# A change to a kernel

A Trainium2 kernel in raw Bass. Each change is traced through the code before it is run; then its result is given, and at the end why.

## The inputs

From the reference program:

~~~python
kernel_name = 'mk_conv_preact_d2_conv_nhwc1024_r4_2fc4df'
~~~

The reference program's inputs, by name, type and shape:

~~~text
x: float32 [4, 16, 16, 256]
L0_conv_w_in: float32 [8, 16]
L0_conv_w_qk: float32 [256, 128]
L0_conv_w_out: float32 [16, 8]
L0_conv_rel_bias: float32 [32, 8]
L1_conv_w_qkv: float32 [768, 256]
L1_conv_w_out: float32 [256, 256]
~~~

## The kernel

This version passes the check below. Parts that the changes do not touch are left out, as marked.

~~~python
import math
from contextlib import ExitStack
import numpy as np
import concourse.bass as bass
from concourse import mybir
F32 = mybir.dt.float32
F32R = mybir.dt.float32r
ALU = mybir.AluOpType
ACT = mybir.ActivationFunctionType
AX = mybir.AxisListType
P = 128
BATCH, HEIGHT, WIDTH, CH = 4, 16, 16, 256
TOK = HEIGHT * WIDTH
TT = TOK // P
CT = CH // P
HD = 16
HA = 8
HB = 16
CHUNK = 4 * WIDTH
NCH = TOK // CHUNK
GRP = 32
GC = CH // GRP
EPS = 1e-5
SCALE = HD ** -0.5
LOWEST = float(np.finfo(np.float32).min)
NBUCKET = 32
MAXDIST = 32
UNITS = 2 * BATCH
BLK = 8
BW = 512
TOEP = CH + P
NDIAG = 512
C_ID, C_GRP, C_SUB, C_HEAD, C_QUAD, C_HALF, C_PAIR, C_LOW = (0, P, 2 * P) + tuple(2 * P + HD + n for n in (0, 8, 12, 14, 18))
C_END = C_LOW + 1
# ... lines 35 to 52 left out
def build(nc, x, w_in, w_qk, w_outa, rel_bias, w_qkv, w_outb, consts, buckets, out):
    with ExitStack() as ctx:
        def sb(name, shape, dt=F32):
            return ctx.enter_context(nc.sbuf_tensor(name, shape, dt))
# ... lines 57 to 68 stand in the diff
        avg = sb("avg", [P, P])
        con = sb("con", [P, C_END])
        minus = sb("minus", [P, P], F32R)
        rb = sb("rb", [NBUCKET, HA])
        Km = sb("Km", [P, 2, 4, TOK], F32R)
        Tk = sb("Tk", [P, HA, TOEP])
        win = sb("win", [HA, HEIGHT])
        wouta = sb("wouta", [HEIGHT, HA])
        WinK = sb("WinK", [P, TT, P])
        WoutK = sb("WoutK", [P, TT, P])
        WQh, WQl, WKh, WKl = (sb(n, [P, 2, P], F32R) for n in ("WQh", "WQl", "WKh", "WKl"))
# ... lines 80 to 85 stand in the diff
        QF = sb("QF", [P, 2, CH])
        KF = sb("KF", [P, 2, CH])
        Qst = sb("Qst", [P, 2, 2, CH], F32R)
# ... lines 89 to 92 left out
        VA = sb("VA", [P, 3, 2, HA, 32])
# ... lines 94 to 102 left out
        mhalf = sb("mhalf", [P, CT])
# ... lines 104 to 113 left out
        PT = sb("PT", [P, BLK, BW])
# ... lines 115 to 117 left out
        wins = PT[0:HA, 6, 0:HEIGHT * WIDTH].rearrange("h (c f) -> h c f", c=HEIGHT)
        woutas = PT[0:HEIGHT, 6, CH:CH + HA * HD].rearrange("c (h f) -> c h f", h=HA)
        wqk = PT[:, 7, 0:2 * P].rearrange("p (a c) -> p a c", a=2)
        hot, diag = PT[0:NBUCKET, 4, :], PT[0:HA, 5, :]
# ... lines 122 to 126 left out
        ON = sb("ON", [P, 2, 2, P])
        OT = sb("OT", [P, 2, 2, P])
        Y = sb("Y", [P, 2, CH])
        bank = [ctx.enter_context(nc.psum_tensor(f"bank{n}", [P, BW], F32)) for n in range(8)]
        S_BANK, Z_BANK, O_BANK, F_BANK, G_BANK = 0, 2, 4, 6, 7
        rows = nc.dram_tensor("bias_rows", (HA, NDIAG), F32, kind="Internal").ap()
        x_in = [sem(f"x_in{b}") for b in range(BATCH)]
        con_in, hot_in, rb_in, win_in, wouta_in = (sem(n) for n in ("con_in", "hot_in", "rb_in", "win_in", "wouta_in"))
        wqk_in, wqkv_in, woutb_in = sem("wqk_in"), sem("wqkv_in"), sem("woutb_in")
        rows_out = sem("rows_out")
        TPARTS = 4
        toep_in = [sem(f"toep_in{n}") for n in range(TPARTS)]
        y_out = [sem(f"y_out{half}") for half in range(2)]
        fills, dve_fills = sem("fills"), sem("dve_fills")
        rounded = sem("rounded")
# ... lines 142 to 154 stand in the diff
        xt_done, gm_done, gv_done, xt_ready, xf_ready, xl_ready = (sem(n) for n in ("xt_done", "gm_done", "gv_done", "xt_ready", "xf_ready", "xl_ready"))
        agg_ready, mom_ready, gve_ready, grs_ready, gnb_ready = (sem(n) for n in ("agg_ready", "mom_ready", "gve_ready", "grs_ready", "gnb_ready"))
        stat_step = sem("stat_step")
        s_done, max_ready, da_ready, d_ready = (sem(n) for n in ("s_done", "max_ready", "da_ready", "d_ready"))
        km_ready, qk_ready = sem("km_ready"), sem("qk_ready")
        zb_ready, qm_ready = sem("zb_ready"), sem("qm_ready")
        z_done, p_ready, pv_done, os_ready = sem("z_done"), sem("p_ready"), sem("pv_done"), sem("os_ready")
        t1_done, rc_ready, on_ready, t2_done, ot_ready, f_done = (sem(n) for n in ("t1_done", "rc_ready", "on_ready", "t2_done", "ot_ready", "f_done"))
        res_ready = sem("res_ready")
# ... lines 164 to 168 left out
        def grouped(t, b):
            return t[:, b].rearrange("p t (g c) -> p t g c", c=GC)
        def spread(t, b):
            return t[:, b].unsqueeze(1).unsqueeze(3).to_broadcast([P, TT, GRP, GC])
# ... lines 173 to 176 left out
        IN_A, IN_B = range(BATCH), range(BATCH, UNITS)
        XR_A, Q_A, K_A, V_A = -8, -6, -4, -2
# ... lines 179 to 181 left out
        def units_a(units):
            return [i for i in units if i in IN_A]
        def units_b(units):
            return [i for i in units if i in IN_B]
        def due(t, when, units):
            i, rest = divmod(t - when, BLK)
            return [i] if rest == 0 and i in units else []
        AHEAD = 2
        GROUPS = [(0, 1), (1, 2), (2, BATCH)]
        SUM_BANK = [O_BANK + 1, O_BANK, O_BANK + 1]
# ... lines 192 to 199 stand in the diff
            sp.dma_start(rows, diag).then_inc(rows_out, 16)
            sp.wait_ge(rows_out, 16)
            for n in range(TPARTS):
                h0, h1 = n * HA // TPARTS, (n + 1) * HA // TPARTS
                sp.dma_start(Tk[:, h0:h1, :], bass.AP(rows.tensor, h0 * NDIAG, [[1, P], [NDIAG, h1 - h0], [1, TOEP]])).then_inc(toep_in[n], 16)
            sp.dma_start(wqkv, w_qkv.rearrange("(a p) c -> p a c", p=P)).then_inc(wqkv_in, 16)
            sp.dma_start(woutb, w_outb.rearrange("(a p) c -> p a c", p=P)).then_inc(woutb_in, 16)
            for i in range(BATCH, UNITS):
                for cp in range(2):
                    n = halves(i - 1) + cp + 1
                    sp.wait_ge(res_ready, n)
                    sp.dma_start(out[i - BATCH, cp * P:(cp + 1) * P, :], Y[:, cp]).then_inc(y_out[cp], 16)
            for half in range(2):
                sp.wait_ge(y_out[half], 16 * BATCH)
        @block.gpsimd
        def _(pool):
            pool.wait_ge(win_in, 16)
            nc.gpsimd.tensor_copy(wins, win[:].unsqueeze(2).to_broadcast([HA, HEIGHT, WIDTH])).then_inc(spread_ready, 1)
            pool.wait_ge(wouta_in, 16)
# ... lines 219 to 239 stand in the diff
                if idx >= DRING:
                    pool.wait_ge(z_done, idx - DRING + 1)
                nc.gpsimd.tensor_tensor(D[:, idx % DRING, 0:CH].rearrange("p (h q) -> p h q", h=2),
                                        con[:, C_ID:C_ID + P].unsqueeze(1).to_broadcast([P, 2, P]),
                                        NM[:, i % 2, 2 * u:2 * u + 2].unsqueeze(2).to_broadcast([P, 2, P]), op=ALU.mult).then_inc(da_ready, 1)
            def high_and_low(i):
# ... lines 246 to 248 left out
                nc.gpsimd.tensor_tensor(Qst[:, i % 2], QF[:], QH[:].bitcast(F32), op=ALU.add).then_inc(q_ready, 1)
            def low_keys(i):
                pool.wait_ge(kh_ready, i + 1)
                nc.gpsimd.tensor_tensor(KL[:, i % 2], KF[:], KH[:, i % 2].bitcast(F32), op=ALU.subtract).then_inc(k_ready, 1)
            def head_queries(i, u):
                b, idx = i - BATCH, (i - BATCH) * BLK + u
# ... lines 255 to 259 left out
                nc.gpsimd.tensor_tensor(
# ... lines 261 to 263 left out
                    op=ALU.mult).then_inc(qk_ready, 1)
            def scale_b(b):
# ... lines 266 to 268 left out
                nc.gpsimd.tensor_tensor(grs[:], gve[:], mhalf[:], op=ALU.pow).then_inc(grs_ready, 1)
            def window_values(b, ahead):
# ... lines 271 to 277 left out
                nc.gpsimd.tensor_copy(VB[0:CHUNK, n, 0, :, 0:HD], VB[0:CHUNK, n, 1, :, 0:HD]).then_inc(vx_ready, 1)
                pool.wait_ge(vx_ready, 3 * b + 1)
                nc.gpsimd.tensor_copy(VB[0:CHUNK, n, 2, :, 0:HD], VB[0:CHUNK, n, 3, :, 0:HD]).then_inc(vx_ready, 1)
                pool.wait_ge(vx_ready, 3 * b + 2)
                nc.gpsimd.tensor_copy(VB[CHUNK:, n, 2, :, 0:HD], VB[CHUNK:, n, 1, :, 0:HD]).then_inc(vx_ready, 1)
# ... lines 283 to 297 stand in the diff
                    low_keys(i)
                for i in due(t, GV_B, IN_B):
                    scale_b(i - BATCH)
                for i in due(t, V_B + 2, IN_B):
                    window_values(i - BATCH, ahead)
# ... lines 303 to 317 stand in the diff
                nc.tensor.matmul(bank[Z_BANK + 1][0:HA, :], rb[:], hot, start=True, stop=True).then_inc(diag_done, 1)
            def query_key_weights():
                pe.wait_ge(con_in, 16)
                pe.wait_ge(wqk_in, 16)
                for a in range(2):
                    last = nc.tensor.transpose(bank[S_BANK][:, a * P:(a + 1) * P], wqk[:, a, :], ident)
                last.then_inc(wqk_done, 1)
            def moments(g, which, ready, done):
                b0, b1 = GROUPS[g]
                pe.wait_ge(ready, g + 1)
# ... lines 328 to 336 stand in the diff
                    if is_a(i - 1):
                        pe.wait_ge(k_ready if i == 1 else kh_ready, i)
                    else:
                        pe.wait_ge(kh_ready, i)
            def project_a(i, step):
# ... lines 342 to 358 stand in the diff
                    for n, (w, v) in enumerate(((WQh, XRh), (WQl, XRh), (WQh, XRl))):
                        if v is XRl:
                            pe.wait_ge(xrl_ready, i + 1)
# ... lines 362 to 365 left out
                if step == 2:
                    for n, (w, v) in enumerate(((WKh, XRh), (WKl, XRh), (WKh, XRl))):
                        for t in range(2):
                            last = nc.tensor.matmul(f[:, t * CH:(t + 1) * CH], w[:, t, :], v[:],
                                                    start=(n + t == 0), stop=(n == 2), skip_group_check=True)
                    last.then_inc(k_done, 1)
# ... lines 372 to 380 stand in the diff
                f, m = bank[F_BANK], bank[G_BANK]
                if step == 0:
                    pe.wait_ge(res_ready, b + 1)
                    wait_bank_f(i)
                    for k in range(CT):
                        for t in range(TT):
                            last = nc.tensor.transpose(f[:, k * TOK + t * P:k * TOK + (t + 1) * P],
                                                       X1[:, b, t, k * P:(k + 1) * P], ident)
                    last.then_inc(xt_done, 1)
                if step == 1:
                    pe.wait_ge(agg_ready, b + 1)
                    pe.wait_ge(v_ready, v_total(i - 1))
                    nc.tensor.matmul(m[:, 0:CT], con[:, C_GRP:C_GRP + P], agg[:, :, 0], start=True, stop=True).then_inc(gm_done, 1)
                if step == 2:
                    pe.wait_ge(mom_ready, b + 1)
                    nc.tensor.matmul(m[:, 4:4 + CT], con[:, C_GRP:C_GRP + P], mom[:], start=True, stop=True).then_inc(gv_done, 1)
                if step in (3, 4):
# ... lines 398 to 404 left out
                    for n, (w, v) in enumerate(((WTh, XTh), (WTl, XTh), (WTh, XTl))):
                        if step == 3 and v is XTl:
                            pe.wait_ge(xl_ready, b + 1)
                        for g in range(2):
                            for k in range(CT):
                                col = (step - 3) * CH + g * P
# ... lines 411 to 413 left out
                if step == 5:
# ... lines 415 to 421 left out
                    last.then_inc(v_done, 1)
# ... lines 423 to 461 left out
            def scores(i, u):
                idx = i * BLK + u
# ... lines 464 to 466 left out
                        pe.wait_ge(kh_ready, i + 1)
                if idx >= 2:
                    pe.wait_ge(max_ready, idx - 1)
# ... lines 470 to 475 stand in the diff
                    pe.wait_ge(d_ready, idx - BATCH * BLK + 1)
                if u == 0:
                    pe.wait_ge(k_ready if is_a(i) else kh_ready, i + 1)
                if idx >= 2:
                    pe.wait_ge(p_ready, idx - 1)
                (shifted_a if is_a(i) else shifted_b)(i, u).then_inc(z_done, 1)
            def values(i, half):
                o = bank[O_BANK + half]
                pe.wait_ge(p_ready, i * BLK + 4 * (half + 1))
                if half == 0:
                    if is_a(i):
                        pe.wait_ge(v_ready, v_total(i))
                        if i == 0:
                            pe.wait_ge(fills, 1)
                    else:
# ... lines 491 to 497 stand in the diff
                    else:
                        pe.wait_ge(ot_ready, halves(i - 1))
                if is_a(i):
# ... lines 501 to 505 left out
                else:
                    for j in range(4):
                        for c2 in range(2):
                            for hh in range(4):
                                h = 4 * j + hh
                                col = j * P + c2 * CHUNK
# ... lines 512 to 516 left out
            def finish(i, half, step):
                n = halves(i - 1) + (half if not is_a(i) else 0) if i else 0
                o = bank[O_BANK + half]
                if step == 0:
                    if is_a(i):
                        pe.wait_ge(os_ready, 2 * (i + 1))
                        for nt in range(2):
                            for q in range(2):
                                col = (2 * nt + q) * P
# ... lines 526 to 531 left out
                if step == 1:
                    pe.wait_ge(on_ready, n + 1)
                    t2 = o
                    for k in range(2):
                        src = ON[:, k, 0, :] if is_a(i) else ON[:, half, k, :]
                        last = nc.tensor.transpose(t2[:, k * P:(k + 1) * P], src, ident)
                    last.then_inc(t2_done, 1)
                if step == 2:
                    pe.wait_ge(ot_ready, n + 1)
                    if is_a(i):
                        for t in range(TT):
                            last = nc.tensor.matmul(bank[O_BANK + 1][:, t * CH:(t + 1) * CH], WoutK[:, t, :],
                                                    OT[:, 0, :, :].rearrange("p a b -> p (a b)"), start=True, stop=True)
                    else:
                        for g in range(2):
                            last = nc.tensor.matmul(o[:, 0:CH], OT[:, half, g, :], WoT[:, g, :], start=(g == 0), stop=(g == 1))
                    last.then_inc(f_done, 1)
# ... lines 549 to 555 stand in the diff
                    pe.wait_ge(woutb_in, 16)
                for m in range(4):
                    if n < 3:
                        src = wqkv[:, 2 * n + m % 2, (m // 2) * P:(m // 2 + 1) * P]
                    else:
                        src = woutb[:, m % 2, (m // 2) * P:(m // 2 + 1) * P]
                    last = nc.tensor.transpose(bank[O_BANK][:, m * P:(m + 1) * P], src, ident)
# ... lines 563 to 574 stand in the diff
            moments(1, 1, part2_ready, var_done)
            pe.wait_ge(rounded, 1)
            for t in range(STEPS):
                if t < UNITS * BLK:
                    scores(t // BLK, t % BLK)
                if 0 <= t - LAG < UNITS * BLK:
# ... lines 581 to 587 stand in the diff
                for step, when in enumerate((XR_A, Q_A, K_A, V_A)):
                    for i in due(t, when, IN_A[1:]):
                        project_a(i, step)
                for step, when in enumerate((XT_B, GM_B, GV_B, Q_B, K_B, V_B)):
                    for i in due(t, when, IN_B):
                        project_b(i, step)
                for units, pv, *steps in FINISH:
                    for half in range(2):
                        for step, when in enumerate(steps):
                            for i in due(t, when[half], units_b(units)):
                                finish(i, half, step)
                    for step, when in enumerate(steps):
                        for i in due(t, when[1], units_a(units)):
                            finish(i, 0, step)
                    for half in range(2):
                        for i in due(t, pv[half], units):
                            values(i, half)
        @block.vector
        def _(dve):
            V = nc.vector
            V.memset(avg[:], 1.0 / (TOK * GC)).then_inc(dve_fills, 1)
# ... lines 609 to 616 stand in the diff
                if step == 0:
                    for b in range(b0, b1):
                        dve.wait_ge(x_in[b], 16)
                    part_sums(g, X, 0, part_ready)
                if step == 1:
                    dve.wait_ge(mean_done, g + 1)
                    if g == 0:
                        mean = m[:, 0:GRP].unsqueeze(1).unsqueeze(3).to_broadcast([P, TT, GRP, GC])
                        V.tensor_tensor(grouped(Xc, 0), grouped(X, 0), mean, op=ALU.subtract).then_inc(cent_ready, 1)
                    else:
                        V.tensor_copy(Mu[:, b0:b1].rearrange("p b g -> p (b g)"), m[:, 0:(b1 - b0) * GRP]).then_inc(mu_ready, 1)
# ... lines 628 to 664 stand in the diff
                    if which == 0:
                        dve.wait_ge(qh_ready, i + 1)
                        V.tensor_tensor(Qst[:, i % 2].rearrange("p t n -> p (t n)"), f[:],
                                        QH[:].rearrange("p t n -> p (t n)").bitcast(F32), op=ALU.add).then_inc(q_ready, 1)
                    else:
                        dve.wait_ge(kh_ready, i + 1)
                        V.tensor_tensor(KL[:, i % 2].rearrange("p t n -> p (t n)"), f[:],
                                        KH[:, i % 2].rearrange("p t n -> p (t n)").bitcast(F32), op=ALU.subtract).then_inc(k_ready, 1)
# ... lines 673 to 682 left out
            def low_weights(n):
                dve.wait_ge(wb_ready, n + 1)
                src = bank[O_BANK][:].rearrange("p (k r) -> p k r", k=2)
                V.tensor_tensor(WTl[:, :, n * CH:(n + 1) * CH], src, WTh[:, :, n * CH:(n + 1) * CH].bitcast(F32),
                                op=ALU.subtract).then_inc(wl_ready, 1)
            def low_x(b):
                dve.wait_ge(xf_ready, b + 1)
                if b:
                    dve.wait_ge(v_done, BATCH + b)
                V.tensor_tensor(XTl[:], XT[:], XTh[:].bitcast(F32), op=ALU.subtract).then_inc(xl_ready, 1)
            def value_rows(i):
                f = bank[G_BANK]
                dve.wait_ge(v_done, i + 1)
                if is_a(i):
                    if i >= 3:
                        dve.wait_ge(pv_done, 2 * (i - 2))
                    V.tensor_copy(VA[:, i % 3, :, :, 0:HD], f[:, 0:2 * P].rearrange("p (m h d) -> p m h d", m=2, d=HD)).then_inc(v_ready, 1)
                else:
                    b = i - BATCH
                    if b == 0:
                        dve.wait_ge(fills, 8)
# ... lines 704 to 706 left out
                    for t in range(TT):
                        V.tensor_copy(VB[:, b % 2, 2 * t + 1, :, 0:HD],
                                      f[:, t * CH:(t + 1) * CH].rearrange("p (h d) -> p h d", d=HD)).then_inc(v_ready, 1)
            def norm_b(b, step):
                m = bank[G_BANK]
                c0 = 4 * b
                if step == 0:
                    dve.wait_ge(xt_done, b + 1)
                    for k in range(CT):
                        V.bn_stats(bst[:, k, :], bank[F_BANK][:, k * TOK:(k + 1) * TOK]).then_inc(stat_step, 1)
# ... lines 717 to 722 left out
                if step == 1:
                    dve.wait_ge(gm_done, b + 1)
                    dve.wait_ge(agg_ready, b + 1)
                    V.tensor_tensor(dev[:], agg[:, :, 0], m[:, 0:CT], op=ALU.subtract).then_inc(stat_step, 1)
# ... lines 727 to 731 left out
                if step == 2:
                    dve.wait_ge(gv_done, b + 1)
                    V.tensor_scalar(gve[:], m[:, 4:4 + CT], EPS, None, ALU.add).then_inc(gve_ready, 1)
                if step == 3:
                    dve.wait_ge(grs_ready, b + 1)
                    V.scalar_tensor_tensor(gnb[:], gm[:], -1.0, grs[:], ALU.mult, ALU.mult).then_inc(gnb_ready, 1)
            def block_max(i, u):
# ... lines 739 to 744 left out
                if is_a(i):
                    if i == 0:
                        dve.wait_ge(toep_in[u * TPARTS // HA], 16)
# ... lines 748 to 752 left out
                else:
                    V.tensor_reduce(NM[:, i % 2, 4 * u:4 * u + 4], s[:].rearrange("p (h m) -> p h m", h=4), AX.X, ALU.max).then_inc(max_ready, 1)
            def diagonal(i, u):
                idx = i * BLK + u
                n = 4
                dve.wait_ge(max_ready, idx + 1)
                dve.wait_ge(z_done, idx - DRING + 1)
                V.tensor_tensor(D[:, idx % DRING, 0:n * P].rearrange("p (h q) -> p h q", h=n),
                                con[:, C_ID:C_ID + P].unsqueeze(1).to_broadcast([P, n, P]),
                                NM[:, i % 2, n * u:n * u + n].unsqueeze(2).to_broadcast([P, n, P]), op=ALU.mult).then_inc(d_ready, 1)
            def biased(i, u):
# ... lines 764 to 767 left out
                V.tensor_tensor(z, z, strip, op=ALU.add).then_inc(zb_ready, 1)
            def divide(i, half):
# ... lines 770 to 772 left out
                V.reciprocal(RC[:, half, :], o[:].rearrange("p (a z) -> p a z", z=32)[:, :, HD]).then_inc(rc_ready, 1)
                dve.wait_ge(rc_ready, n + 1)
                if is_a(i):
                    V.tensor_tensor(ON[:, :, 0, :].rearrange("p n (h d) -> p n h d", d=HD),
                                    o[:].rearrange("p (n h z) -> p n h z", n=2, z=32)[:, :, :, 0:HD],
                                    RC[:, half, :].rearrange("p (n h) -> p n h", n=2).unsqueeze(3).to_broadcast([P, 2, HA, HD]),
                                    op=ALU.mult).then_inc(on_ready, 1)
                else:
                    V.tensor_tensor(ON[:, half].rearrange("p g (h d) -> p (g h) d", d=HD),
                                    o[:].rearrange("p (h z) -> p h z", z=32)[:, :, 0:HD],
                                    RC[:, half, :].unsqueeze(2).to_broadcast([P, HB, HD]), op=ALU.mult).then_inc(on_ready, 1)
            def residual(i, half):
                n = (halves(i - 1) if i else 0) + (0 if is_a(i) else half)
                o = bank[O_BANK + 1] if is_a(i) else bank[O_BANK + half]
                dve.wait_ge(f_done, n + 1)
                if is_a(i):
                    V.tensor_tensor(X1[:, i].rearrange("p t c -> p (t c)"), o[:], X[:, i].rearrange("p t c -> p (t c)"),
                                    op=ALU.add).then_inc(res_ready, 1)
                else:
                    b = i - BATCH
                    if b:
# ... lines 794 to 813 stand in the diff
            for t in range(STEPS):
                ahead = t - LAG + AHEAD
                if BATCH * BLK <= ahead < UNITS * BLK:
                    diagonal(ahead // BLK, ahead % BLK)
                if t < UNITS * BLK:
                    block_max(t // BLK, t % BLK)
# ... lines 820 to 834 stand in the diff
                    low_x(i - BATCH)
                if t in (4, 5, 7):
                    low_weights((4, 5, 7).index(t))
                for i in due(t, Q_B + 1, IN_B):
                    queries_keys(i, 0)
                for units, pv, t1, t2, out_step in FINISH:
                    for half in range(2):
                        for i in due(t, t1[half], units_b(units)):
                            divide(i, half)
                        for i in due(t, out_step[half] + 1, units_b(units)):
                            residual(i, half)
                    for i in due(t, t1[1], units_a(units)):
                        divide(i, 0)
                    for i in due(t, out_step[1] + 1, units_a(units)):
                        residual(i, 0)
# ... lines 850 to 859 stand in the diff
                if b == 0:
                    act.wait_ge(cent_ready, 1)
# ... lines 862 to 872 stand in the diff
                dst = WTh[:, :, n * CH:(n + 1) * CH] if n < 3 else WoT[:]
                A.activation(dst, src, ACT.Copy).then_inc(wb_ready, 1)
            def projected(i, which):
# ... lines 876 to 885 stand in the diff
                            act.wait_ge(q_ready, i)
                        last = A.activation(QH[:].rearrange("p t n -> p (t n)"), f[:], ACT.Copy, scale=con[:, C_LOW:C_LOW + 1])
                        if i:
                            last = A.activation(QF[:].rearrange("p t n -> p (t n)"), f[:], ACT.Copy)
                        last.then_inc(qh_ready, 1)
                    if which == 2:
# ... lines 892 to 899 left out
                else:
                    b = i - BATCH
                    if which == 0:
                        act.wait_ge(gnb_ready, b + 1)
                        if b:
                            act.wait_ge(v_done, i)
                        for dst, ready in ((XTh, xt_ready), (XT, xf_ready)):
                            for k in range(CT):
                                last = A.activation(dst[:, k, :], f[:, k * TOK:(k + 1) * TOK], ACT.Identity,
                                                    bias=gnb[:, k:k + 1], scale=grs[:, k:k + 1])
                            last.then_inc(ready, 1)
                    if which == 1:
# ... lines 912 to 914 left out
                        A.activation(Qn[:, b % 2].rearrange("p g n -> p (g n)"), f[:], ACT.Copy).then_inc(qh_ready, 1)
                    if which == 2:
# ... lines 917 to 919 left out
                        src = f[:].rearrange("p (g n) -> p g n", g=2)
# ... lines 921 to 924 left out
            def head_queries(i, u):
                idx = i * BLK + u
                if u == 0:
                    act.wait_ge(q_ready, i + 1)
                if idx >= MRING:
                    act.wait_ge(z_done, idx - MRING + 1)
                A.activation(QM[:, idx % MRING, :], Qst[:, i % 2, u // 4, :].bitcast(F32), ACT.Copy,
                             scale=con[:, C_PAIR + u % 4:C_PAIR + u % 4 + 1]).then_inc(qm_ready, 1)
            def head_keys(i, g):
# ... lines 934 to 937 left out
                for a in range(4):
                    last = A.activation(Km[:, g, a, :], Kf[:, b % 3, g, CHUNK:CHUNK + TOK], ACT.Copy,
                                        scale=con[:, C_QUAD + a:C_QUAD + a + 1])
                last.then_inc(km_ready, 1)
            def probabilities(i, u):
# ... lines 943 to 948 left out
                A.activation(PT[:, u, :], bank[Z_BANK + u % 2][:], ACT.Exp, scale=SCALE).then_inc(p_ready, 1)
            def unnormalised(i, half):
# ... lines 951 to 954 left out
                A.activation(OS[:, half, 0:w], bank[O_BANK + half][:, 0:w], ACT.Copy).then_inc(os_ready, 1)
            def normalised(i, half):
                n = (halves(i - 1) if i else 0) + (0 if is_a(i) else half)
                t2 = bank[O_BANK + half]
                act.wait_ge(t2_done, n + 1)
                if i:
# ... lines 961 to 980 stand in the diff
                    probabilities((t - LAG) // BLK, (t - LAG) % BLK)
                ahead = t + AHEAD
                if ahead < BATCH * BLK:
                    head_queries(ahead // BLK, ahead % BLK)
                for step, when in enumerate((XR_A, Q_A, K_A)):
                    for i in due(t, when, IN_A[1:]):
                        projected(i, step)
                for step, when in enumerate((GV_B + 1, Q_B, K_B)):
                    for i in due(t, when, IN_B):
# ... lines 990 to 1002 left out
def kernel(x, L0_conv_w_in, L0_conv_w_qk, L0_conv_w_out, L0_conv_rel_bias, L1_conv_w_qkv, L1_conv_w_out):
# ... lines 1004 to 1006 left out
    consts, buckets = shape_constants()
# ... lines 1008 to 1018 left out
~~~

## The check

Each version is built for the chip and then run in the instruction-level simulator with its race detector on. The run must end, and the outputs must be finite and agree with the reference within bounds. A version can fail by a data race, a semaphore race, a deadlock, NaN or inf, wrong values, a read of memory that it has not written, or a refusal by the build. The simulator fills memory that was never written with NaN and refuses most reads of bytes that still belong to an earlier tile.

## Change 1, to the kernel above

~~~diff
--- before.py
+++ after.py
@@ -57,12 +57,13 @@
         def sem(name):
             return ctx.enter_context(nc.semaphore(name))
         X = sb("X", [P, BATCH, TT, CH])
-        Xn = sb("Xn", [P, BATCH, TT, CH])
+        Sq = sb("Sq", [P, BATCH, TT, CH])
         X1 = sb("X1", [P, BATCH, TT, CH])
-        Xc, Sq = X1, Xn
-        Part = sb("Part", [P, 2, BATCH, TT, GRP])
+        Xc = X1
+        Part = sb("Part", [P, 2, BATCH, GRP])
         Mu = sb("Mu", [P, BATCH, GRP])
-        Sd = sb("Sd", [P, BATCH, GRP])
+        Sd = sb("Sd", [P, GRP])
+        vpe = sb("vpe", [P, BATCH, GRP])
         Rs = sb("Rs", [P, BATCH, GRP])
         eps = sb("eps", [P, 1])
         warm = sb("warm", [P, 2])
@@ -80,6 +81,7 @@
         WTh = sb("WTh", [P, CT, 3 * CH], F32R)
         WTl = sb("WTl", [P, CT, 3 * CH], F32R)
         WoT = sb("WoT", [P, 2, CH])
+        XF = sb("XF", [P, CH])
         XRh = sb("XRh", [P, CH], F32R)
         XRl = sb("XRl", [P, CH], F32R)
         QH = sb("QH", [P, 2, CH], F32R)
@@ -142,13 +144,13 @@
         spread_ready = sem("spread_ready")
         small_done, small_ready = sem("small_done"), sem("small_ready")
         diag_done, diag_ready = sem("diag_done"), sem("diag_ready")
-        wqk_done, wqk_ready = sem("wqk_done"), sem("wqk_ready")
+        wqk_done, wqk_high, wqk_ready = sem("wqk_done"), sem("wqk_high"), sem("wqk_ready")
         wb_done, wb_ready, wl_ready = sem("wb_done"), sem("wb_ready"), sem("wl_ready")
         part_ready, mean_done, mu_ready = sem("part_ready"), sem("mean_done"), sem("mu_ready")
         cent_ready, cent_pool, sq_ready = sem("cent_ready"), sem("cent_pool"), sem("sq_ready")
         part2_ready, var_done, sd_ready, rs_ready = sem("part2_ready"), sem("var_done"), sem("sd_ready"), sem("rs_ready")
-        xn_dve, xn_pool = sem("xn_dve"), sem("xn_pool")
-        xr_done, xr_ready, xrl_ready = sem("xr_done"), sem("xr_ready"), sem("xrl_ready")
+        vpe_ready, rs_pool = sem("vpe_ready"), sem("rs_pool")
+        xr_done, xs_ready, xr_ready, xrl_ready = sem("xr_done"), sem("xs_ready"), sem("xr_ready"), sem("xrl_ready")
         q_done, k_done, v_done = sem("q_done"), sem("k_done"), sem("v_done")
         qh_ready, kh_ready, q_ready, k_ready, v_ready = (sem(n) for n in ("qh_ready", "kh_ready", "q_ready", "k_ready", "v_ready"))
         vx_ready = sem("vx_ready")
@@ -192,8 +194,7 @@
         @block.sync
         def _(sp):
             sp.dma_start(X[:, 0], x[0].rearrange("(t p) c -> p t c", p=P)).then_inc(x_in[0], 16)
-            sp.dma_start(rb[:], rel_bias).then_inc(rb_in, 16)
-            sp.dma_start(hot, buckets).then_inc(hot_in, 16)
+            sp.dma_start(con[:], consts).then_inc(con_in, 16)
             for b in range(1, BATCH):
                 sp.dma_start(X[:, b], x[b].rearrange("(t p) c -> p t c", p=P)).then_inc(x_in[b], 16)
             sp.wait_ge(diag_ready, 1)
@@ -219,21 +220,23 @@
             nc.gpsimd.tensor_copy(woutas, wouta[:].unsqueeze(2).to_broadcast([HEIGHT, HA, HD])).then_inc(spread_ready, 1)
             nc.gpsimd.memset(VA[:, :, :, :, HD:], 1.0).then_inc(fills, 1)
             nc.gpsimd.memset(mhalf[:], -0.5).then_inc(fills, 1)
-            for n in range(2):
+            def value_fills(n):
                 pool.wait_ge(fills, 2 + 3 * n)
                 nc.gpsimd.memset(VB[:, n, 1:, :, HD:], 1.0).then_inc(fills, 1)
                 pool.wait_ge(fills, 3 + 3 * n)
                 nc.gpsimd.memset(VB[0:CHUNK, n, 0, :, HD:], 1.0).then_inc(fills, 1)
                 pool.wait_ge(fills, 4 + 3 * n)
                 nc.gpsimd.memset(VB[CHUNK:, n, 0], 0.0).then_inc(fills, 1)
-            pool.wait_ge(fills, 8)
             def center(g):
                 pool.wait_ge(mu_ready, g)
                 for b in range(*GROUPS[g]):
                     nc.gpsimd.tensor_tensor(grouped(Xc, b), grouped(X, b), spread(Mu, b), op=ALU.subtract).then_inc(cent_pool, 1)
-            def scale(g, b):
-                pool.wait_ge(rs_ready, g + 1)
-                nc.gpsimd.tensor_tensor(grouped(Xn, b)[:, :, ::-1, ::-1], grouped(Xc, b), spread(Rs, b), op=ALU.mult).then_inc(xn_pool, 1)
+            def deviation(g):
+                b0, b1 = GROUPS[g]
+                pool.wait_ge(fills, 2)
+                pool.wait_ge(vpe_ready, g)
+                nc.gpsimd.tensor_tensor(Rs[:, b0:b1].rearrange("p b g -> p (b g)"), vpe[:, b0:b1].rearrange("p b g -> p (b g)"),
+                                        mhalf[:, 0:1].to_broadcast([P, (b1 - b0) * GRP]), op=ALU.pow).then_inc(rs_pool, 1)
             def diagonal(i, u):
                 idx = i * BLK + u
                 pool.wait_ge(max_ready, idx + 1)
@@ -283,15 +286,17 @@
                 pool.wait_ge(vx_ready, 3 * b + 3)
             center(1)
             center(2)
-            scale(1, 1)
+            deviation(1)
             for t in range(STEPS):
                 ahead = t - LAG + AHEAD
                 if 0 <= ahead < BATCH * BLK:
                     diagonal(ahead // BLK, ahead % BLK)
                 if BATCH * BLK <= ahead < UNITS * BLK:
                     head_queries(ahead // BLK, ahead % BLK)
-                if t in (3, 4):
-                    scale(2, t - 1)
+                if t == 3:
+                    deviation(2)
+                if t in (5, 6):
+                    value_fills(t - 5)
                 for i in due(t, Q_A + 1, IN_A[1:]):
                     high_and_low(i)
                 for i in due(t, K_A + 1, IN_A[1:]):
@@ -303,15 +308,18 @@
         @block.tensor
         def _(pe):
             ident = con[:, C_ID:C_ID + P]
-            def small_weights():
+            def small_weights(which):
                 pe.wait_ge(con_in, 16)
-                pe.wait_ge(spread_ready, 2)
+                pe.wait_ge(spread_ready, which + 1)
                 small = bank[Z_BANK]
-                for t in range(TT):
-                    lhs = wins[:, t * 8:(t + 1) * 8, :].rearrange("h c f -> h (c f)")
-                    nc.tensor.matmul(small[:, t * HA:(t + 1) * HA], lhs, con[0:HA, C_ID:C_ID + HA], start=True, stop=True)
-                lhs = woutas.rearrange("c h f -> c (h f)")
-                nc.tensor.matmul(small[:, 64:64 + HEIGHT], lhs, con[0:HEIGHT, C_ID:C_ID + HEIGHT], start=True, stop=True).then_inc(small_done, 1)
+                if which == 0:
+                    for t in range(TT):
+                        lhs = wins[:, t * 8:(t + 1) * 8, :].rearrange("h c f -> h (c f)")
+                        last = nc.tensor.matmul(small[:, t * HA:(t + 1) * HA], lhs, con[0:HA, C_ID:C_ID + HA], start=True, stop=True)
+                else:
+                    lhs = woutas.rearrange("c h f -> c (h f)")
+                    last = nc.tensor.matmul(small[:, 64:64 + HEIGHT], lhs, con[0:HEIGHT, C_ID:C_ID + HEIGHT], start=True, stop=True)
+                last.then_inc(small_done, 1)
             def bias_rows():
                 pe.wait_ge(rb_in, 16)
                 pe.wait_ge(hot_in, 16)
@@ -328,9 +336,8 @@
                 if g == 2:
                     pe.wait_ge(rs_ready, 1)
                 col = 256 * which
-                for t in range(TT):
-                    last = nc.tensor.matmul(bank[SUM_BANK[g]][:, col:col + (b1 - b0) * GRP], avg[:],
-                                            Part[:, which, b0:b1, t, :], start=(t == 0), stop=(t == TT - 1))
+                last = nc.tensor.matmul(bank[SUM_BANK[g]][:, col:col + (b1 - b0) * GRP], avg[:],
+                                        Part[:, which, b0:b1, :], start=True, stop=True)
                 last.then_inc(done, 1)
             def wait_bank_f(i):
                 if i > 0:
@@ -342,17 +349,17 @@
                 f = bank[G_BANK if step % 2 else F_BANK]
                 if step == 0:
                     if i == 0:
-                        pe.wait_ge(xn_dve, 1)
-                        pe.wait_ge(small_ready, 2)
+                        pe.wait_ge(cent_ready, 1)
+                        pe.wait_ge(small_ready, 1)
                     else:
-                        pe.wait_ge(xn_pool, i)
+                        pe.wait_ge(cent_pool, i)
                     wait_bank_f(i)
                     for t in range(TT):
-                        last = nc.tensor.matmul(f[:, 0:CH], WinK[:, t, :], Xn[:, i, t, :], start=(t == 0), stop=(t == TT - 1))
+                        last = nc.tensor.matmul(f[:, 0:CH], WinK[:, t, :], Xc[:, i, t, :], start=(t == 0), stop=(t == TT - 1))
                     last.then_inc(xr_done, 1)
                 if step == 1:
                     if i == 0:
-                        pe.wait_ge(wqk_ready, 4)
+                        pe.wait_ge(wqk_ready, 2)
                     else:
                         pe.wait_ge(v_ready, v_total(i - 1))
                     pe.wait_ge(xr_ready, i + 1)
@@ -372,9 +379,7 @@
                 if step == 3:
                     pe.wait_ge(qh_ready if i else q_ready, i + 1)
                     for m in range(2):
-                        for t in range(TT):
-                            last = nc.tensor.matmul(f[:, m * P:(m + 1) * P], Xn[:, i, t, m * P:(m + 1) * P], WinK[:, t, :],
-                                                    start=(t == 0), stop=(t == TT - 1))
+                        last = nc.tensor.transpose(f[:, m * P:(m + 1) * P], XF[:, m * P:(m + 1) * P], ident)
                     last.then_inc(v_done, 1)
             def project_b(i, step):
                 b = i - BATCH
@@ -470,6 +475,8 @@
                 (scores_a if is_a(i) else scores_b)(i, u).then_inc(s_done, 1)
             def shifted(i, u):
                 idx = i * BLK + u
+                if idx == 0:
+                    pe.wait_ge(small_ready, 2)
                 if is_a(i):
                     pe.wait_ge(da_ready, idx + 1)
                 else:
@@ -491,7 +498,8 @@
                         pe.wait_ge(vx_ready, 3 * (i - BATCH + 1))
                     if i == 0:
                         pe.wait_ge(wb_ready, 4)
-                        pe.wait_ge(rs_ready, 3)
+                        pe.wait_ge(vpe_ready, 2)
+                        pe.wait_ge(small_ready, 2)
                 if i > 0:
                     if half == 1 or not is_a(i - 1):
                         pe.wait_ge(res_ready, halves(i - 1) - (0 if is_a(i - 1) else 1 - half))
@@ -549,7 +557,7 @@
             def weights_b(n):
                 if n == 0:
                     pe.wait_ge(wqkv_in, 16)
-                    pe.wait_ge(rs_ready, 2)
+                    pe.wait_ge(vpe_ready, 1)
                 else:
                     pe.wait_ge(wl_ready, n)
                 if n == 3:
@@ -563,12 +571,13 @@
                 last.then_inc(wb_done, 1)
             pe.wait_ge(dve_fills, 1)
             moments(0, 0, part_ready, mean_done)
+            small_weights(0)
+            moments(1, 0, part_ready, mean_done)
+            query_key_weights()
             bias_rows()
-            query_key_weights()
             moments(0, 1, part2_ready, var_done)
-            small_weights()
-            moments(1, 0, part_ready, mean_done)
             project_a(0, 0)
+            small_weights(1)
             moments(2, 0, part_ready, mean_done)
             project_a(0, 1)
             project_a(0, 2)
@@ -581,7 +590,7 @@
                     shifted((t - LAG) // BLK, (t - LAG) % BLK)
                 if t == 0:
                     project_a(0, 3)
-                if t == 1:
+                if t == 2:
                     moments(2, 1, part2_ready, var_done)
                 if t in (4, 5, 7, 9):
                     weights_b((4, 5, 7, 9).index(t))
@@ -609,8 +618,9 @@
             V.memset(eps[:], EPS).then_inc(dve_fills, 1)
             def part_sums(g, src, which, done):
                 b0, b1 = GROUPS[g]
-                V.tensor_reduce(Part[:, which, b0:b1].rearrange("p b t g -> p (b t g)"),
-                                src[:, b0:b1].rearrange("p b t (g c) -> p (b t g) c", c=GC), AX.X, ALU.add).then_inc(done, 1)
+                for b in range(b0, b1):
+                    last = V.tensor_reduce(Part[:, which, b], src[:, b].rearrange("p t (g c) -> p g t c", c=GC), AX.XY, ALU.add)
+                last.then_inc(done, 1)
             def norm_x(g, step):
                 b0, b1 = GROUPS[g]
                 m = bank[SUM_BANK[g]]
@@ -628,37 +638,48 @@
                 if step == 2:
                     dve.wait_ge(sq_ready, b1)
                     part_sums(g, Sq, 1, part2_ready)
-                if step == 3:
-                    dve.wait_ge(sd_ready, g + 1)
-                    V.reciprocal(Rs[:, b0:b1], Sd[:, b0:b1]).then_inc(rs_ready, 1)
-                    if g == 0:
-                        dve.wait_ge(rs_ready, 1)
-                        V.tensor_tensor(grouped(Xn, 0)[:, :, ::-1, ::-1], grouped(Xc, 0), spread(Rs, 0), op=ALU.mult).then_inc(xn_dve, 1)
-            def small_weights():
+                if step == 3 and g == 0:
+                    dve.wait_ge(sd_ready, 1)
+                    V.reciprocal(Rs[:, 0], Sd[:]).then_inc(rs_ready, 1)
+                if step == 3 and g > 0:
+                    dve.wait_ge(var_done, g + 1)
+                    V.tensor_scalar(vpe[:, b0:b1].rearrange("p b g -> p (b g)"), m[:, 256:256 + (b1 - b0) * GRP],
+                                    EPS, None, ALU.add).then_inc(vpe_ready, 1)
+            def small_weights(which):
                 dve.wait_ge(con_in, 16)
-                dve.wait_ge(small_done, 1)
+                dve.wait_ge(small_done, which + 1)
                 sub = con[:, C_SUB:C_SUB + HD]
                 small = bank[Z_BANK]
-                V.tensor_tensor(WinK[:].rearrange("p t (h f) -> p (t h) f", f=HD),
-                                small[:, 0:TT * HA].unsqueeze(2).to_broadcast([P, TT * HA, HD]),
-                                sub.unsqueeze(1).to_broadcast([P, TT * HA, HD]), op=ALU.mult).then_inc(small_ready, 1)
-                V.tensor_tensor(WoutK[:].rearrange("p t (c f) -> p (t c) f", f=WIDTH),
-                                small[:, 64:64 + HEIGHT].unsqueeze(2).to_broadcast([P, HEIGHT, WIDTH]),
-                                sub.unsqueeze(1).to_broadcast([P, HEIGHT, WIDTH]), op=ALU.mult).then_inc(small_ready, 1)
+                if which == 0:
+                    V.tensor_tensor(WinK[:].rearrange("p t (h f) -> p (t h) f", f=HD),
+                                    small[:, 0:TT * HA].unsqueeze(2).to_broadcast([P, TT * HA, HD]),
+                                    sub.unsqueeze(1).to_broadcast([P, TT * HA, HD]), op=ALU.mult).then_inc(small_ready, 1)
+                else:
+                    V.tensor_tensor(WoutK[:].rearrange("p t (c f) -> p (t c) f", f=WIDTH),
+                                    small[:, 64:64 + HEIGHT].unsqueeze(2).to_broadcast([P, HEIGHT, WIDTH]),
+                                    sub.unsqueeze(1).to_broadcast([P, HEIGHT, WIDTH]), op=ALU.mult).then_inc(small_ready, 1)
             def query_key_weights():
-                dve.wait_ge(wqk_done, 1)
                 for k, (high, low) in enumerate(((WQh, WQl), (WKh, WKl))):
+                    dve.wait_ge(wqk_high, k + 1)
                     src = bank[S_BANK][:, 0:2 * P].rearrange("p (h k d) -> p h k d", k=2, d=HD)[:, :, k, :]
                     src = src.unsqueeze(2).to_broadcast([P, HA, 2, HD])
                     high, low = (w[:].rearrange("p t (h r d) -> p (t h) r d", r=2, d=HD) for w in (high, low))
-                    V.tensor_copy(high, src).then_inc(wqk_ready, 1)
-                    dve.wait_ge(wqk_ready, 2 * k + 1)
                     V.tensor_tensor(low, src, high.bitcast(F32), op=ALU.subtract).then_inc(wqk_ready, 1)
+            def scaled_xr(i):
+                dve.wait_ge(xr_done, i + 1)
+                if i == 0:
+                    dve.wait_ge(rs_ready, 1)
+                else:
+                    dve.wait_ge(rs_pool, min(i, 2))
+                    dve.wait_ge(v_done, i)
+                V.tensor_tensor(XF[:].rearrange("p (g c) -> p g c", c=GC)[:, ::-1, ::-1],
+                                bank[F_BANK][:, 0:CH].rearrange("p (g c) -> p g c", c=GC),
+                                Rs[:, i].unsqueeze(2).to_broadcast([P, GRP, GC]), op=ALU.mult).then_inc(xs_ready, 1)
             def low_xr(i):
                 dve.wait_ge(xr_ready, i + 1)
                 if i:
                     dve.wait_ge(k_done, i)
-                V.tensor_tensor(XRl[:], bank[F_BANK][:, 0:CH], XRh[:].bitcast(F32), op=ALU.subtract).then_inc(xrl_ready, 1)
+                V.tensor_tensor(XRl[:], XF[:], XRh[:].bitcast(F32), op=ALU.subtract).then_inc(xrl_ready, 1)
             def queries_keys(i, which):
                 if is_a(i):
                     f = bank[G_BANK if which == 0 else F_BANK]
@@ -794,20 +815,20 @@
                         dve.wait_ge(y_out[half], 16 * b)
                     V.tensor_tensor(Y[:, half], o[:, 0:CH], X1[:, b, half, :], op=ALU.add).then_inc(res_ready, 1)
             norm_x(0, 0)
+            norm_x(1, 0)
             norm_x(0, 1)
-            dve.wait_ge(diag_done, 1)
-            V.tensor_copy(diag, bank[Z_BANK + 1][0:HA, :]).then_inc(diag_ready, 1)
+            small_weights(0)
+            norm_x(1, 1)
             norm_x(0, 2)
-            norm_x(1, 0)
             query_key_weights()
             norm_x(0, 3)
-            small_weights()
-            norm_x(1, 1)
             norm_x(2, 0)
+            scaled_xr(0)
+            norm_x(2, 1)
+            low_xr(0)
+            norm_x(1, 2)
+            small_weights(1)
             V.tensor_scalar(minus[:], con[:, C_ID:C_ID + P], 0.0, -1.0, ALU.mult, ALU.add).then_inc(rounded, 1)
-            low_xr(0)
-            norm_x(2, 1)
-            norm_x(1, 2)
             queries_keys(0, 0)
             queries_keys(0, 1)
             norm_x(1, 3)
@@ -820,15 +841,18 @@
                 if 0 <= t - LAG < BATCH * BLK:
                     biased((t - LAG) // BLK, (t - LAG) % BLK)
                 if t == 0:
-                    norm_x(2, 2)
                     value_rows(0)
                 if t == 1:
+                    norm_x(2, 2)
+                if t == 2:
                     norm_x(2, 3)
                 for i in due(t, V_A + 1, IN_A[1:]) + due(t, V_B + 1, IN_B):
                     value_rows(i)
                 for step, when in enumerate((XT_B, GM_B, GV_B, GV_B + 1)):
                     for i in due(t, when, IN_B):
                         norm_b(i - BATCH, step)
+                for i in due(t, XR_A, IN_A[1:]):
+                    scaled_xr(i)
                 for i in due(t, XR_A + 1, IN_A[1:]):
                     low_xr(i)
                 for i in due(t, GV_B + 2, IN_B):
@@ -850,10 +874,11 @@
         @block.scalar
         def _(act):
             A = nc.scalar
-            act.dma_start(con[:], consts).then_inc(con_in, 16)
             act.dma_start(win[:], w_in).then_inc(win_in, 16)
+            act.dma_start(rb[:], rel_bias).then_inc(rb_in, 16)
+            act.dma_start(hot, buckets).then_inc(hot_in, 16)
+            act.dma_start(wqk, w_qk.rearrange("(a p) c -> p a c", p=P)).then_inc(wqk_in, 16)
             act.dma_start(wouta[:], w_outa).then_inc(wouta_in, 16)
-            act.dma_start(wqk, w_qk.rearrange("(a p) c -> p a c", p=P)).then_inc(wqk_in, 16)
             act.wait_ge(dve_fills, 2)
             A.activation(warm[:, 0:1], eps[:], ACT.Sqrt)
             def squares(b):
@@ -862,11 +887,18 @@
                 else:
                     act.wait_ge(cent_pool, b)
                 A.activation(Sq[:, b], Xc[:, b], ACT.Square).then_inc(sq_ready, 1)
-            def deviation(g):
-                b0, b1 = GROUPS[g]
-                act.wait_ge(var_done, g + 1)
-                A.activation(Sd[:, b0:b1].rearrange("p b g -> p (b g)"), bank[SUM_BANK[g]][:, 256:256 + (b1 - b0) * GRP],
-                             ACT.Sqrt, bias=eps[:]).then_inc(sd_ready, 1)
+            def deviation():
+                act.wait_ge(var_done, 1)
+                A.activation(Sd[:], bank[SUM_BANK[0]][:, 256:256 + GRP], ACT.Sqrt, bias=eps[:]).then_inc(sd_ready, 1)
+            def high_weights():
+                act.wait_ge(wqk_done, 1)
+                for k, high in enumerate((WQh, WKh)):
+                    src = bank[S_BANK][:, 0:2 * P].rearrange("p (h k d) -> p h k d", k=2, d=HD)[:, :, k, :]
+                    A.activation(high[:].rearrange("p t (h r d) -> p (t h) r d", r=2, d=HD),
+                                 src.unsqueeze(2).to_broadcast([P, HA, 2, HD]), ACT.Copy).then_inc(wqk_high, 1)
+            def bias_diagonals():
+                act.wait_ge(diag_done, 1)
+                A.activation(diag, bank[Z_BANK + 1][0:HA, :], ACT.Copy).then_inc(diag_ready, 1)
             def weights_b(n):
                 act.wait_ge(wb_done, n + 1)
                 src = bank[O_BANK][:].rearrange("p (k r) -> p k r", k=2)
@@ -876,10 +908,10 @@
                 f = bank[G_BANK if which == 1 else F_BANK]
                 if is_a(i):
                     if which == 0:
-                        act.wait_ge(xr_done, i + 1)
+                        act.wait_ge(xs_ready, i + 1)
                         if i:
                             act.wait_ge(k_done, i)
-                        A.activation(XRh[:], f[:, 0:CH], ACT.Copy).then_inc(xr_ready, 1)
+                        A.activation(XRh[:], XF[:], ACT.Copy).then_inc(xr_ready, 1)
                     if which == 1:
                         act.wait_ge(q_done, i + 1)
                         if i:
@@ -961,20 +993,19 @@
                     act.wait_ge(f_done, halves(i - 1) - (0 if is_a(i - 1) else 1 - half))
                 A.activation(OT[:, 0 if is_a(i) else half].rearrange("p a b -> p (a b)"), t2[:, 0:2 * P], ACT.Copy).then_inc(ot_ready, 1)
             squares(0)
-            deviation(0)
+            high_weights()
+            bias_diagonals()
+            deviation()
+            squares(1)
             projected(0, 0)
-            squares(1)
             projected(0, 1)
             projected(0, 2)
             head_queries(0, 0)
             head_queries(0, 1)
-            deviation(1)
             squares(2)
             squares(3)
+            A.activation(warm[:, 1:2], eps[:], ACT.Exp)
             for t in range(STEPS):
-                if t == 1:
-                    deviation(2)
-                    A.activation(warm[:, 1:2], eps[:], ACT.Exp)
                 if t in (4, 5, 7, 9):
                     weights_b((4, 5, 7, 9).index(t))
                 if 0 <= t - LAG < UNITS * BLK:
~~~

### Trace

1. Hunks in order.
   - Buffers: `Xn` becomes `Sq`, `Part` loses its t axis, `Sd` shrinks, `vpe` and `XF` are added.
   - Semaphores: `wqk_high`, `vpe_ready`, `rs_pool`, `xs_ready` are added and `xn_dve`, `xn_pool` dropped.
   - DMAs: `con` moves to SP, `rb` and `hot` to ACT.
   - Pool: `value_fills` runs at t=5,6 and `deviation` uses pow; `scale` is gone.
   - PE: split `small_weights`, single-matmul `moments`, projection from `Xc`, transposes of `XF`, new waits in `shifted`, `values` and `weights_b`, new prologue order.
   - DVE: XY reduction, `vpe`, split small weights, `scaled_xr`, new order.
   - ACT: `high_weights`, `bias_diagonals`, `XRh` from `XF`, new order.

2. Space per partition: `Part` 2048 to 1024 bytes, `Sd` 512 to 128, `vpe` +512, `XF` +1024. The net is +128 bytes and the total cannot be formed from the printed lines. Growth is small.

3. Is the sum still right? `part_sums` views a batch as `p g t c`, shape [128, 32, 2, 8], and reduces XY into [128, 32]. The matmul with `avg` = 1/(256*8) adds 128 partitions, so t is summed on DVE instead of by PSUM accumulation. For g=2, `Part[:, which, 2:4, :]` supplies 64 columns, matching `(b1-b0)*GRP`. The same mean results.

4. Does moving Rs past the convolution change values? `WinK` contracts over tokens only and Rs depends on batch and group, with equal rows because `avg` is constant. `scaled_xr` multiplies group g by `Rs[:, i]` and writes `[:, ::-1, ::-1]`, the reversal that `Xn` had. V was Xn^T times WinK, which is the transpose of the scaled result; two 128-column transposes of `XF` give it. On Pool, `pow` of variance plus EPS with -0.5 gives the reciprocal deviation.

5. Who writes `Rs` before each read? i=0: ACT `Sd`, DVE reciprocal, `rs_ready` 1. i=1: `vpe_ready` 1, Pool `rs_pool` 1. i=2 and 3: `min(i, 2)` = 2, covering batches 2 and 3 from `deviation(2)`. `mhalf` is covered by `fills` 2, the second Pool memset.

6. Reuse of `XF`: `scaled_xr(i)` waits `v_done` i, so the transposes of unit i-1 are finished. Those transposes wait for `qh_ready` or `q_ready`, whose chain follows the ACT read and the DVE `low_xr` read. ACT waits `xs_ready`, and DVE `low_xr` waits `xr_ready`. The chain closes for i=1 at t=0 and for i=3 at t=16.

7. `Xc` aliases `X1`. Could `residual(i)` overwrite it before the convolution or `squares` reads it? The residual waits `f_done` of the same unit, after `project_a(i, 0)` on PE. All squares run in ACT's prologue, before the probabilities that lead there. `cent_pool` i covers batch i for i=1, 2, 3. This hazard is ordered.

8. Prologue trip for deadlock.
   - DVE gives `part_ready` 1 and 2, takes `mean_done` 1, gives `cent_ready`, takes `small_done` 1 and `mean_done` 2, then `sq_ready` 1.
   - PE reaches moments(1,0) without needing `small_ready`, then transposes wqk, runs `bias_rows`, and moments(0,1) after `part2_ready` 1.
   - ACT runs squares(0), the high weights, the diagonal, and deviation after `var_done` 1.
   - DVE takes `wqk_high` 1 and 2, then `sd_ready`; `rs_ready` 1 follows, and norm_x(2,0) gives `part_ready` 3.
   - PE project_a(0,0), small_weights(1) and moments(2,0) then meet scaled_xr(0), norm_x(2,1) and low_xr(0). moments(1,1) gets `part2_ready` 2 from norm_x(1,2).
   - squares(1) needs `cent_pool` 1, which Pool gives after `mu_ready` 1, already issued. No cycle forms.

9. Loop trips. At t=0 PE issues project_a(0,3), then project_a(1,0); DVE does value_rows(0), then scaled_xr(1). At t=1 DVE gives `part2_ready` 3; at t=2 PE runs moments(2,1) and DVE takes `var_done` 3; at t=3 Pool takes `vpe_ready` 2. At t=8 scaled_xr(2) needs `xr_done` 3 from the same PE step and `v_done` 2 from t=6. The last, t=16, has the same form.

10. PSUM banks.
    - Bank 2: small_weights(1) on PE follows project_a(0,0), which waited `small_ready` 1, so DVE's first read is over; shifted idx 0 waits `small_ready` 2.
    - Bank 3: the diagonal read moved to ACT. PE passes `xr_ready` 1, which ACT raises later in its FIFO, long before shifted idx 1.
    - Banks 4 and 5: moments(2,0) waits `rs_ready` 1; `weights_b(0)` waits `vpe_ready` 1; values waits `vpe_ready` 2.
    - Bank 0: scores come after `wqk_ready` 2, which follows both `wqk_high` increments.

11. Bank 0 again: may ACT and DVE read it together? ACT's k=1 copy follows k=0 with no wait on DVE, while DVE's k=0 subtraction starts at `wqk_high` 1 and reads `bank[S_BANK]`. The Trainium skill's PSUM page counts read against read from two engines on one bank and quadrant as a collision. Nothing orders these two reads, so on silicon this is a real exposure. No byte is written by either in PSUM, so a detector that compares reads with writes finds no conflict. Whether the check counts such pairs is not settled by the code. Their SBUF outputs are separate: WKh against WQl.

12. PT aliases: `hot` (row 4), `diag` (5), `wins`/`woutas` (6, columns 0:256 and 256:384) and `wqk` (7) are read before exponentials write PT. The matmul reads precede shifted on PE. The row DMA precedes `toep_in`, which DVE's block_max waits for. The waits inside `probabilities` are left out.

13. Fills: `value_fills(0)` waits 2 and raises to 5; `value_fills(1)` waits 5 and raises to 8. DVE's first VB write still waits `fills` 8. `mhalf` and VA need only 2 and 1. Pool is the only incrementer, so each threshold has one meaning.

14. Legality: Pool touches only SBUF (`vpe`, `mhalf`, `Rs`). ACT's `high_weights` uses three free dims, [8, 2, 16], into F32R, the form the DVE copy used. The PE transpose of fp32 `XF` into bank 7 is ordinary.

15. Weighing: values, counts and buffer lifetimes close. The one open point is the overlapping ACT and DVE reads of bank 0, possible only if read pairs count as a conflict. The riskiest new buffer is `XF`, closed by `dve.wait_ge(v_done, i)`. The forecast is a pass, with a bank conflict as the main alternative.

Verdict before the run: it passes the check (chance of passing: 69 in 100).

### Result

The version failed with a data race.

~~~text
PsumBankConflict: PSUM bank conflict (core 0): DVE READ(bank0) and the earlier Activation READ(bank0) both use PSUM bank 0, partitions 0-31, and nothing orders them: the earlier instruction is Activation instruction #9 and engine DVE is only synchronized with Activation instructions through #8.
Prior Instruction I-2450 : ACT Activation out=[dt.float32r@WKh_set:[[256, 128], [1, 256]]] in=[dt.float32@bank0_set+16:[[512, 128], [32, 8], [0, 2], [1, 16]], 0, 1, 0] func=ActivationFunctionType.Copy  update:S[wqk_high]++1
Current Instruction I-1801 : DVE TensorTensor wait:S[wqk_high]>=1 out=[dt.float32r@WQl_set:[[256, 128], [1, 256]]] in=[dt.float32@bank0_set:[[512, 128], [32, 8], [0, 2], [1, 16]], dt.float32@WQh_set:[[256, 128], [1, 256]]] op=AluOpType.subtract  update:S[wqk_ready]++1
~~~

## Trying a fix

Step 11 found this. Activation #9 is the k=1 `WKh` copy; the `WQl` subtraction waits `wqk_high` 1, so DVE is synchronized only through #8, both reading bank0. The first subtraction must wait for both copies: count 2.

~~~diff
--- before.py
+++ after.py
@@ -661,5 +661,5 @@
             def query_key_weights():
                 for k, (high, low) in enumerate(((WQh, WQl), (WKh, WKl))):
-                    dve.wait_ge(wqk_high, k + 1)
+                    dve.wait_ge(wqk_high, 2)
                     src = bank[S_BANK][:, 0:2 * P].rearrange("p (h k d) -> p h k d", k=2, d=HD)[:, :, k, :]
                     src = src.unsqueeze(2).to_broadcast([P, HA, 2, HD])
~~~

Both ACT copies now end before DVE first reads bank 0, and `wqk_ready` 2 still holds off the scores. `high_weights` waits only `wqk_done`, so no cycle arises, and count 2 is reached by two increments. No buffer or semaphore is added. The printed uses of banks 2 to 7 appear ordered; a second fault hidden by this first one, or numerical bounds, remains the risk. Chance of passing: 85 in 100.

The patched version failed with a data race.

~~~text
RaceCondition: Serialization hazard (Pool instruction with Q7 core 0 writing SBUF partitions 64-79 then Pool instruction with Q7 core 4 writing SBUF partitions 64-79): the earlier instruction is Pool instruction #22 and engine Pool is only synchronized with Pool instructions through #21 when the current instruction issues; two Q7 cores both reading, or both writing, the same 16 SBUF partitions at the same time can corrupt data and hang the Pool engine (seen on trn2 hardware). Make the Pool engine wait for the earlier instruction's completion before it issues the current one.
Earlier instruction:
I-119 :  PL Memset wait:S[fills]>=4 out=[dt.float32@VB_set+262144:[[4096, 64], [1, 512]]] mode=Const constant=0  update:S[fills]++1
Current instruction:
[cut]
~~~

### A second try, on top of the first

The bank 0 report is gone; a second fault that it hid now shows. The earlier instruction is the Pool memset of `VB[CHUNK:, n, 0]` with n=0: it waits `fills` 4 and starts at partition 64, so Q7 core 0 writes partitions 64-79. The current instruction is cut. By the printed code, at t=5 `low_keys(1)` follows, since `due(5, K_A + 1, ...)` gives 8 = 1 * 8; its `kh_ready` wait does not cover the reported memset, and its core 4 writes the same partitions of `KL`. The change deleted `pool.wait_ge(fills, 8)` and moved the fills into the loop, where the wait for 5 comes only at t=6. After n=1 no wait for 8 stands either. Each `value_fills(n)` must end by waiting for its own last memset, 5 + 3 * n.

~~~diff
--- before.py
+++ after.py
@@ -228,4 +228,5 @@
                 pool.wait_ge(fills, 4 + 3 * n)
                 nc.gpsimd.memset(VB[CHUNK:, n, 0], 0.0).then_inc(fills, 1)
+                pool.wait_ge(fills, 5 + 3 * n)
             def center(g):
                 pool.wait_ge(mu_ready, g)
~~~

The counts become 5 and 8, both reached by Pool's own earlier memsets, so the waits cannot deadlock, and increments not counted are issued after them. Every later Pool instruction then follows the memset that starts at partition 64. The memset itself already waits for the one before it, and `window_values` waits `vx_ready` after each copy. No buffer changes. A further hidden fault or a numerical bound is the remaining risk. Chance of passing: 86 in 100.

The patched version passed the check.

The last run passes, so both reported pairs are now ordered; no chip ran the patched version. It cures both faults. It gives up only some overlap: DVE's first subtraction with ACT's second copy, and Pool work with the last memset of each `value_fills`. The second try takes the current instruction and the reach of its `kh_ready` wait from the code: the message is cut there and the lines that raise `kh_ready` are left out, but the message has Pool synchronized only through #21, short of the memset. The new wait for 8 was not tested alone, and no message names the memset of n=1.

## Why change 1 failed

The first rule is the PSUM page's in the Trainium skill: two engines on one bank and quadrant at once collide, reads against reads included. Before the change DVE alone made these reads.

The second is in the second message: two Q7 cores must not both read, or both write, the same 16 partitions at once, and Pool's program order is no barrier between them. Before the change the wait for 5 stood right behind the reported memset; the change put other Pool work between them. The deleted wait for 8 had guarded the last memset of n=1.

On a chip, by the skill, overlapping reads raise `PSUM_COLLISION` and mostly return wrong data.

The trace in hindsight. Step 11 found the exact pair, then discounted it: "a detector that compares reads with writes finds no conflict". It left open whether the check counts read pairs; the first message shows that it does. Step 15 made the failure depend on the same doubt and forecast a pass. Its "one open point" was false: the end of `value_fills` was a second.

Step 10's sentence on bank 0 is true but orders only PE against the reads, not DVE against ACT, which step 11 then took up.

Step 13 closed the fills on thresholds alone. It looked at no Pool instruction after `value_fills`, and so missed that the helper now ended without a wait on its own last memset. The second run reported that memset, and the patched version adds the wait. Step 9 walked t=0 to 3, then t=8 and t=16, so it did not walk Pool's work at t=5 and 6, where the fills had been moved.

To carry over. When a change splits work on one PSUM bank and quadrant between two engines, check that every access of one engine, reads included, is ordered against every access of the other. A semaphore raised per piece orders only the pieces already counted, not the next read of the same bank. When Pool work moves, look also at the Pool instructions that now follow it, up to the next wait that covers it: where one starts at another partition, so that a different core gets the same 16 partitions, it may need a wait on the moved instruction.
